# A change to a kernel

A Trainium2 kernel in Tile. Each change is traced through the code before it is run; then its result is given, and at the end why.

## The inputs

The reference program's inputs, by name, type and shape:

~~~text
x: float32 [64, 128, 128]
ctx_768: float32 [64, 77, 96]
L0_xattn_w_q: float32 [128, 1024]
L0_xattn_w_kv: float32 [96, 2048]
L0_xattn_w_out: float32 [1024, 128]
L0_xattn_b_out: float32 [128]
L0_ffn_router_w: float32 [8, 128]
L0_ffn_w1: float32 [8, 176, 128]
L0_ffn_w2: float32 [8, 128, 176]
L0_ffn_w3: float32 [8, 176, 128]
L0_ffn_sw1: float32 [176, 128]
L0_ffn_sw2: float32 [128, 176]
L0_ffn_sw3: float32 [176, 128]
~~~

## The kernel

This version passes the check below.

~~~python
from contextlib import ExitStack
import concourse.bass as bass
import concourse.tile as tile
from concourse import mybir
from concourse._compat import with_exitstack
from concourse.masks import make_identity
F32 = mybir.dt.float32
BF16 = mybir.dt.bfloat16
I32 = mybir.dt.int32
AF = mybir.ActivationFunctionType
ALU = mybir.AluOpType
AX = mybir.AxisListType
B, NQ, D = 64, 128, 128
NKV, DC = 77, 96
KP = 96
NH, HD = 16, 64
INNER = NH * HD
NT = NH * KP // 128
E, I = 8, 176
IR = I - 128
HI = 64 + IR
W1, W3, WR, W2F, W2R, WALL = 0, 128, 256, 256 + HI, 384 + HI, 512 + HI
G = 4
NG = B // G
SETS = (7, 5, 3)
QUAD = 4
def n_quads(n):
    return -(-(2 * n * G * NQ // 128 + E - 1) // QUAD)
T = G * NQ
TK = G * NKV
EPS = 1e-5
AHEAD = 2
NAT = 3
NHR = 3
NX1 = 3
DW = D + 2
NOWHERE = 1e6
LEAST = 2.0**-126
SCALE = HD ** -0.5
@with_exitstack
def xattn_moe_kernel(
    ctx: ExitStack,
    tc: tile.TileContext,
    x: bass.AP,
    ctxT: bass.AP,
    wqT: bass.AP,
    wkT: bass.AP,
    wvT: bass.AP,
    w_out: bass.AP,
    b_out: bass.AP,
    rwT: bass.AP,
    wx: bass.AP,
    wsh: bass.AP,
    out: bass.AP,
):
    nc = tc.nc
    PSUM = bass.MemoryType.PSUM
    const = ctx.enter_context(tc.tile_pool(name="const", bufs=1))
    grp = ctx.enter_context(tc.tile_pool(name="grp", bufs=2))
    dram = ctx.enter_context(tc.tile_pool(name="dram", bufs=1, space=bass.MemoryType.DRAM))
    small = ctx.enter_context(tc.tile_pool(name="small", bufs=3))
    ps_s = ctx.enter_context(tc.tile_pool(name="ps_s", bufs=1, space=PSUM))
    ps_g = ctx.enter_context(tc.tile_pool(name="ps_g", bufs=6, space=PSUM))
    fold = tc.alloc_tile_pool(name="fold", bufs=1)
    wqT_sb = fold.tile([HD, NH, D], F32, name="wqT_sb")
    wkT_sb = fold.tile([HD, NH, DC], F32, name="wkT_sb")
    wvT_sb = fold.tile([HD, NH, DC], F32, name="wvT_sb")
    wo_sb = fold.tile([HD, NH, D], F32, name="wo_sb")
    nc.sync.dma_start(out=wkT_sb, in_=wkT.rearrange("(h p) d -> p h d", p=HD))
    nc.scalar.dma_start(out=wqT_sb, in_=wqT.rearrange("(h p) d -> p h d", p=HD))
    def load_inputs(g):
        xg = grp.tile([128, G, D], F32, tag="xg", name=f"xg_{g}", bufs=2)
        nc.sync.dma_start(out=xg, in_=x[g * G : (g + 1) * G].rearrange("b t d -> t b d"))
        cT = grp.tile([DC, G, KP], F32, tag="cT", name=f"cT_{g}", bufs=3)
        nc.sync.dma_start(out=cT, in_=ctxT[:, g * G : (g + 1) * G, :])
        return xg, cT
    inputs = {0: load_inputs(0)}
    nc.scalar.dma_start(out=wvT_sb, in_=wvT.rearrange("(h p) d -> p h d", p=HD))
    nc.sync.dma_start(out=wo_sb, in_=w_out.rearrange("(h p) d -> p h d", p=HD))
    bo_sb = const.tile([128, D], F32, name="bo_sb")
    rw_sb = const.tile([D, E], F32, name="rw_sb")
    wsh_sb = const.tile([128, WALL], F32, name="wsh_sb")
    nc.scalar.dma_start(out=bo_sb, in_=b_out.rearrange("(o d) -> o d", o=1).broadcast_to([128, D]))
    nc.sync.dma_start(out=rw_sb, in_=rwT)
    nc.sync.dma_start(out=wsh_sb, in_=wsh)
    ident = const.tile([128, 128], F32, name="ident")
    make_identity(nc, ident)
    mhalf = const.tile([128, G], F32, name="mhalf")
    nc.gpsimd.memset(mhalf, -0.5)
    ats = []
    for i in range(NAT):
        a = const.tile([128, 8, KP], F32, name=f"at_{i}")
        nc.gpsimd.memset(a, 0.0)
        ats.append(a)
    most = max(SETS)
    rows = most * T + 128
    nb = QUAD * n_quads(most)
    rank = const.tile([128, G, E], F32, name="rank")
    upto = const.tile([128, E, E], F32, name="upto")
    first_row = const.tile([128, E], F32, name="first_row")
    block_no = const.tile([128, nb], F32, name="block_no")
    block_row = const.tile([128, nb], F32, name="block_row")
    ones = const.tile([128, 128], BF16, name="ones")
    before = const.tile([128, 128], BF16, name="before")
    dest = const.tile([128, most, 2 * G], F32, name="dest")
    spare = const.tile([128, nb], F32, name="spare")
    hrs = [const.tile([128, T], F32, name=f"hr_{i}") for i in range(NHR)]
    nobody = const.tile([128, DW], F32, name="nobody")
    def iota(to, pattern, base, step):
        nc.gpsimd.iota(to, pattern, base=base, channel_multiplier=step, allow_small_or_imprecise_dtypes=True)
    def more_constants():
        for e in range(E):
            nc.gpsimd.memset(rank[:, :, e : e + 1], float(E - e))
        nc.gpsimd.memset(upto, 0.0)
        for e in range(E):
            nc.gpsimd.memset(upto[:, e, : e + 1], 1.0)
            nc.gpsimd.memset(first_row[:, e : e + 1], float(e * rows))
        iota(block_no, [[1, nb]], 0, 0)
        iota(block_row, [[128, nb]], 0, 0)
        nc.gpsimd.memset(ones, 1.0)
        nc.gpsimd.affine_select(before, ones, [[1, 128]], ALU.is_gt, 0.0, base=0, channel_multiplier=-1)
        iota(dest, [[2 * T, most], [1, 2 * G]], 0, 2 * G)
        iota(spare, [[128, nb]], most * 2 * T, 1)
        for h in hrs:
            nc.gpsimd.memset(h, 0.0)
        nc.gpsimd.memset(nobody, 0.0)
        nc.gpsimd.memset(nobody[:, D : D + 1], NOWHERE)
        for to in sent:
            nc.sync.dma_start(out=to[E * rows :, :], in_=nobody)
    sent = [dram.tile([E * rows + 128, DW], F32, name=f"sent_{i}") for i in range(len(SETS))]
    answers = [dram.tile([most * 2 * T + nb * 128, D], F32, name=f"answers_{i}") for i in range(len(SETS))]
    parked = [dram.tile([128, G, D], F32, name=f"parked_{g}") for g in range(NG)]
    wkq_sb = const.tile([DC, NH, D], F32, name="wkq_sb")
    wvo_sb = const.tile([DC, NH, D], F32, name="wvo_sb")
    def bank(name, p=128):
        return ps_g.tile([128, 512], F32, tag="g", name=name)[:p]
    def fold_weights(dst, left, right, name):
        for q in range(NH // 4):
            pw = bank(f"{name}_{q}", DC)
            for k in range(4):
                h = 4 * q + k
                nc.tensor.matmul(pw[:, k * D : (k + 1) * D], left[:, h, :], right[:, h, :], start=True, stop=True)
            to = dst[:, 4 * q : 4 * q + 4, :].rearrange("p h d -> p (h d)")
            if q % 2 == 0:
                nc.scalar.copy(to, pw)
            else:
                nc.vector.tensor_copy(to, pw)
    fold_weights(wkq_sb, wkT_sb, wqT_sb, "pwq")
    fold_weights(wvo_sb, wvT_sb, wo_sb, "pwv")
    fold.release()
    bat = ctx.enter_context(tc.tile_pool(name="bat", bufs=2))
    ffn = ctx.enter_context(tc.tile_pool(name="ffn", bufs=2))
    per_set = ctx.enter_context(tc.tile_pool(name="per_set", bufs=2))
    class Norm:
        def __init__(self, name, src):
            self.name, self.src = name, src
        def stats(self):
            st = small.tile([128, G, 6], F32, tag="st", name=f"st_{self.name}")
            self.mv = small.tile([128, G, 2], F32, tag="mv", name=f"mv_{self.name}")
            for b in range(G):
                nc.vector.bn_stats(st[:, b, :], self.src[:, b, :])
            for b in range(G):
                nc.vector.bn_aggr(self.mv[:, b, :], st[:, b, :])
            ve = small.tile([128, G], F32, tag="ve", name=f"ve_{self.name}")
            nc.vector.tensor_scalar(ve, self.mv[:, :, 1], EPS, None, ALU.add)
            self.rs = small.tile([128, G], F32, tag="rs", name=f"rs_{self.name}")
            nc.gpsimd.tensor_tensor(self.rs, ve, mhalf, ALU.pow)
        def scale(self, to):
            self.to = to
            for b in range(G):
                nc.vector.tensor_scalar(
                    to[:, b, :], self.src[:, b, :], self.mv[:, b, 0:1], self.rs[:, b : b + 1], ALU.subtract, ALU.mult
                )
        def transposed(self, tag):
            pt = bank(f"pxT_{self.name}")
            for b in range(G):
                nc.tensor.transpose(pt[:, b * 128 : (b + 1) * 128], self.to[:, b, :], ident)
            xT = grp.tile([D, T], F32, tag=tag, name=f"{tag}_{self.name}")
            nc.scalar.copy(xT, pt)
            return xT
    def over_keys(a):
        return a.rearrange("p r (j o) -> p r j o", o=1).broadcast_to([128, 2, 4, NKV])
    class Attention:
        def __init__(self, g):
            self.g = g
            self.xg, self.cT = inputs.pop(g)
            self.norm = Norm(f"a{g}", self.xg)
            self.kx = grp.tile([D, NH, TK], F32, tag="kx", name=f"kx_{g}")
            self.vo, self.aT, self.at = {}, {}, {}
        def normed(self):
            xn = grp.tile([128, G, D], F32, tag="xn", name=f"xn_{self.g}", bufs=1)
            self.norm.scale(xn)
        def transpose(self):
            self.xnT = self.norm.transposed("xnT")
        def residual(self):
            self.x1 = grp.tile([128, G, D], F32, tag="x1", name=f"x1_{self.g}", bufs=NX1)
            nc.gpsimd.tensor_tensor(
                self.x1, self.xg, bo_sb.rearrange("p (o d) -> p o d", o=1).broadcast_to([128, G, D]), ALU.add
            )
        def keys(self, h):
            pk = bank(f"pk_{self.g}_{h}")
            nc.tensor.matmul(
                pk[:, :TK].rearrange("p (b k) -> p b k", k=NKV),
                wkq_sb[:, h, :],
                self.cT[:, :, :NKV],
                start=True,
                stop=True,
            )
            nc.scalar.copy(self.kx[:, h, :], pk[:, :TK])
        def scores(self, b, t):
            n = f"{self.g}_{b}_{t}"
            ts, ks = slice(b * NQ, (b + 1) * NQ), slice(b * NKV, (b + 1) * NKV)
            ps = ps_s.tile([128, 2, 512], F32, tag="s", name=f"ps_{n}")
            for r in range(2):
                h = 8 * t + 4 * r
                nc.tensor.matmul(
                    ps[:, r, : 4 * NKV].rearrange("p (j k) -> p j k", k=NKV),
                    self.xnT[:, ts],
                    self.kx[:, h : h + 4, ks],
                    start=True,
                    stop=True,
                )
            sc = ps[:, :, : 4 * NKV].rearrange("p r (j k) -> p r j k", k=NKV)
            mx = small.tile([128, 2, 4], F32, tag="mx", name=f"mx_{n}")
            nc.vector.tensor_reduce(mx, sc, AX.X, ALU.max)
            full = ats[(2 * (self.g * G + b) + t) % NAT]
            at = full.rearrange("p (r j) k -> p r j k", r=2)[:, :, :, :NKV]
            nc.vector.tensor_tensor(at, sc, over_keys(mx), ALU.subtract)
            self.at[b, t] = full
        def exps(self, b, t):
            at = self.at[b, t].rearrange("p (r j) k -> p r j k", r=2)[:, :, :, :NKV]
            nc.scalar.activation(at, at, AF.Exp, scale=SCALE)
        def weights(self, b, t):
            n = f"{self.g}_{b}_{t}"
            at = self.at[b, t].rearrange("p (r j) k -> p r j k", r=2)[:, :, :, :NKV]
            sm = small.tile([128, 2, 4], F32, tag="sm", name=f"sm_{n}")
            nc.vector.tensor_reduce(sm, at, AX.X, ALU.add)
            ri = small.tile([128, 2, 4], F32, tag="ri", name=f"ri_{n}")
            nc.vector.reciprocal(ri, sm)
            nc.gpsimd.tensor_tensor(at, at, over_keys(ri), ALU.mult)
        def values(self, b):
            self.vo[b] = vo = bat.tile([128, NT, D], F32, tag="vo", name=f"vo_{self.g}_{b}")
            for i in range(3):
                pv = bank(f"pv_{self.g}_{b}_{i}")
                for r in range(4):
                    h, k = divmod(4 * i + r, 3)
                    nc.tensor.matmul(
                        pv[r * 32 : (r + 1) * 32],
                        self.cT[:, b, 32 * k : 32 * (k + 1)],
                        wvo_sb[:, h::4, :],
                        start=True,
                        stop=True,
                    )
                dst = vo[:, i::3, :]
                src = pv.rearrange("p (m d) -> p m d", d=D)
                if i == 1:
                    nc.vector.tensor_copy(dst, src)
                else:
                    nc.scalar.copy(dst, src)
        def transposes(self, b, t):
            n = f"{self.g}_{b}_{t}"
            if t == 0:
                self.aT[b] = bat.tile([128, NT, NQ], F32, tag="aT", name=f"aT_{self.g}_{b}")
            aT = self.aT[b]
            keys = self.at.pop((b, t)).rearrange("p h k -> p (h k)")
            for i, m in enumerate((4, 2)):
                pa = bank(f"pa_{n}_{i}")
                for j in range(m):
                    c = 512 * i + 128 * j
                    nc.tensor.transpose(pa[:, j * NQ : (j + 1) * NQ], keys[:, c : c + 128], ident)
                dst = aT[:, 6 * t + 4 * i : 6 * t + 4 * i + m, :].rearrange("p m q -> p (m q)")
                nc.scalar.copy(dst, pa[:, : m * NQ])
        def out(self, b):
            vo, aT = self.vo.pop(b), self.aT.pop(b)
            py = bank(f"py_{self.g}_{b}")
            for m in range(NT):
                nc.tensor.matmul(py[:, :D], aT[:, m, :], vo[:, m, :], start=(m == 0), stop=(m == NT - 1))
            nc.vector.tensor_tensor(self.x1[:, b, :], py[:, :D], self.x1[:, b, :], ALU.add)
    def wide(a, shape):
        return a.rearrange("p (b o) -> p b o", o=1).broadcast_to(shape)
    def tops(a, shape):
        return a.rearrange("p (o e) -> p o e", o=1).broadcast_to(shape)
    class Set:
        def __init__(self, i, start):
            self.i, self.start, self.n = i, start, SETS[i]
            self.quads = n_quads(self.n)
            self.count = None
            self.scatters = []
            self.answered = []
    hr_no = [0]
    def gated(name, up):
        p1 = bank(f"p1_{name}")
        up(p1, W1, 128)
        p3 = bank(f"p3_{name}")
        up(p3, W3, 128)
        a = ffn.tile([128, T], F32, tag="a", name=f"a_{name}")
        nc.scalar.activation(a, p1, AF.Tanh, scale=0.5)
        u = ffn.tile([128, T], F32, tag="u", name=f"u_{name}")
        nc.vector.scalar_tensor_tensor(u, a, 1.0, p1, ALU.add, ALU.mult)
        h = ffn.tile([128, T], F32, tag="h", name=f"h_{name}", bufs=3)
        nc.vector.tensor_tensor(h, u, p3, ALU.mult)
        return h
    def gated_rest(name, up):
        pr = bank(f"ph_{name}")
        up(pr, WR, HI)
        a = ffn.tile([128, T], F32, tag="a", name=f"ar_{name}")
        nc.scalar.activation(a[:IR], pr[:IR], AF.Tanh, scale=0.5)
        u = ffn.tile([128, T], F32, tag="u", name=f"ur_{name}")
        nc.vector.scalar_tensor_tensor(u[64:HI], a[:IR], 1.0, pr[:IR], ALU.add, ALU.mult)
        hr = hrs[hr_no[0] % NHR]
        hr_no[0] += 1
        nc.vector.tensor_tensor(hr[:IR], u[64:HI], pr[64:HI], ALU.mult)
        return hr
    class Router:
        def __init__(self, g, st, x1):
            self.g, self.st, self.x1 = g, st, x1
            self.j = g - st.start if st else None
            self.norm = Norm(f"f{g}", x1)
        def t3(self, tag):
            return small.tile([128, G, E], F32, tag=tag, name=f"{tag}_{self.g}", bufs=1)
        def t2(self, tag):
            return small.tile([128, G], F32, tag=tag, name=f"{tag}_{self.g}", bufs=1)
        def stats(self):
            self.norm.stats()
        def normed(self):
            self.pay = grp.tile([128, 2, G, DW], F32, tag="pay", name=f"pay_{self.g}", bufs=1)
            self.norm.scale(self.pay[:, 0, :, :D])
        def transpose(self):
            self.x2T = self.norm.transposed("x2T")
            nc.scalar.copy(self.pay[:, 1, :, :D], self.pay[:, 0, :, :D])
        def logits(self):
            pl = bank(f"pl_{self.g}")
            for b in range(G):
                nc.tensor.matmul(
                    pl[:, b * E : (b + 1) * E], self.x2T[:, b * NQ : (b + 1) * NQ], rw_sb, start=True, stop=True
                )
            self.lg = lg = self.t3("lg")
            nc.vector.tensor_copy(lg.rearrange("p b e -> p (b e)"), pl[:, : G * E])
            m = self.t2("gm")
            nc.vector.tensor_reduce(m, lg, AX.X, ALU.max)
            self.sc = sc = self.t3("gsc")
            nc.vector.tensor_tensor(sc, lg, wide(m, sc.shape), ALU.subtract)
            nc.scalar.activation(sc, sc, AF.Exp)
        def first_max(self, src, k):
            mk = self.t2(f"gm{k}")
            nc.vector.tensor_reduce(mk, src, AX.X, ALU.max)
            eq = self.t3(f"geq{k}")
            nc.vector.tensor_tensor(eq, src, wide(mk, src.shape), ALU.is_equal)
            nc.vector.tensor_tensor(eq, eq, rank, ALU.mult)
            ik = self.t2(f"gi{k}")
            nc.vector.tensor_reduce(ik, eq, AX.X, ALU.max)
            nc.vector.tensor_tensor(self.oh[:, k], eq, wide(ik, src.shape), ALU.is_equal)
        def choose(self):
            sc = self.sc
            s = self.t2("gs")
            nc.vector.tensor_reduce(s, sc, AX.X, ALU.add)
            ri = self.t2("gri")
            nc.vector.reciprocal(ri, s)
            nc.vector.tensor_tensor(sc, sc, wide(ri, sc.shape), ALU.mult)
            nc.vector.scalar_tensor_tensor(sc, sc, LEAST, sc, ALU.is_ge, ALU.mult)
            self.oh = small.tile([128, 2, G, E], F32, tag="oh", name=f"oh_{self.g}", bufs=1)
            self.first_max(sc, 0)
            rest = self.t3("grest")
            nc.vector.scalar_tensor_tensor(rest, self.oh[:, 0], -2.0, sc, ALU.mult, ALU.add)
            self.first_max(rest, 1)
        def place(self):
            st, g, j, oh = self.st, self.g, self.j, self.oh
            sel = small.tile([128, G, E], BF16, tag="sel", name=f"sel_{g}", bufs=2)
            nc.vector.tensor_tensor(sel, oh[:, 0], oh[:, 1], ALU.add)
            pr = bank(f"pr_{g}")[:, : G * E]
            nc.tensor.matmul(pr, before, sel.rearrange("p b e -> p (b e)"), start=True, stop=False)
            if j:
                nc.tensor.matmul(
                    pr.rearrange("p (b e) -> p b e", e=E), ones, tops(st.count, [128, G, E]), start=False, stop=False
                )
            for k in range(1, G):
                nc.tensor.matmul(
                    pr[:, k * E :],
                    ones,
                    sel[:, : G - k, :].rearrange("p b e -> p (b e)"),
                    start=False,
                    stop=(k == G - 1),
                )
            at = self.t3("place")
            nc.vector.tensor_tensor(
                at, pr.rearrange("p (b e) -> p b e", e=E), tops(first_row, [128, G, E]), ALU.add
            )
            pos = small.tile([128, 2 * G], F32, tag="pos", name=f"pos_{g}", bufs=1)
            for src, to, by in ((at, pos, 1.0), (self.lg, self.pay[:, :, :, D + 1].rearrange("p c b -> p c b"), 0.5)):
                m = small.tile([128, 2, G, E], F32, tag="picked", name=f"picked_{g}", bufs=2)
                for k in range(2):
                    nc.vector.scalar_tensor_tensor(m[:, k], oh[:, k], by, src, ALU.mult, ALU.mult)
                if to is pos:
                    nc.vector.tensor_reduce(pos, m.rearrange("p c b e -> p (c b) e"), AX.X, ALU.add)
                else:
                    nc.vector.tensor_reduce(to, m, AX.X, ALU.add)
            self.row = small.tile([128, 2 * G], I32, tag="row", name=f"row_{g}", bufs=2)
            nc.vector.tensor_copy(self.row, pos)
            nc.vector.tensor_copy(
                self.pay[:, :, :, D], dest[:, j, :].rearrange("p (c b) -> p c b", c=2)
            )
            count = small.tile([128, E], BF16, tag="count", name=f"count_{g}", bufs=2)
            part = small.tile([128, E], F32, tag="part", name=f"part_{g}", bufs=1)
            nc.vector.tensor_reduce(part, sel.rearrange("p b e -> p e b"), AX.X, ALU.add)
            if j:
                nc.vector.tensor_tensor(count, part, st.count, ALU.add)
            else:
                nc.vector.tensor_copy(count, part)
            st.count = count
        def send(self, c, b):
            st = self.st
            i = c * G + b
            ins = nc.gpsimd.indirect_dma_start(
                out=sent[st.i],
                out_offset=bass.IndirectOffsetOnAxis(ap=self.row[:, i : i + 1], axis=0),
                in_=self.pay[:, c, b, :],
                in_offset=None,
            )
            for other in st.scatters:
                tc.declare_no_dep(ins.ins, other.ins, reason="rows of their own")
            st.scatters.append(ins)
        def up(self, to, c, m):
            nc.tensor.matmul(to[:m], wsh_sb[:, c : c + m], self.x2T, start=True, stop=True)
        def shared_up(self):
            self.h = gated(f"s{self.g}", self.up)
        def shared_rest(self):
            self.hr = gated_rest(f"s{self.g}", self.up)
        def shared_down(self):
            py = bank(f"pf_{self.g}")
            for b in range(G):
                ts = slice(b * NQ, (b + 1) * NQ)
                nc.tensor.matmul(py[:, ts], self.h[:, ts], wsh_sb[:, W2F:W2R], start=True, stop=False)
                nc.tensor.matmul(py[:, ts], self.hr[:, ts], wsh_sb[:, W2R:], start=False, stop=True)
            x1f = self.x1.rearrange("p b d -> p (b d)")
            nc.vector.scalar_tensor_tensor(x1f, py, 0.5, x1f, ALU.mult, ALU.add)
        def park(self):
            nc.sync.dma_start(out=parked[self.g], in_=self.x1)
    class Dense(Router):
        def __init__(self, g, st, x1):
            super().__init__(g, st, x1)
            self.w, self.he, self.hre = {}, {}, {}
        def gates(self):
            sel = self.t3("place")
            nc.vector.tensor_tensor(sel, self.oh[:, 0], self.oh[:, 1], ALU.add)
            self.gate = self.t3("gate")
            nc.vector.scalar_tensor_tensor(self.gate, self.lg, 0.5, sel, ALU.mult, ALU.mult)
        def load(self, e):
            self.w[e] = ffn.tile([128, WALL], F32, tag="w", name=f"w_d{e}", bufs=3 * QUAD)
            nc.sync.dma_start(out=self.w[e], in_=wx[e * 128 : (e + 1) * 128, :])
        def up_of(self, e):
            def up(to, c, m):
                nc.tensor.matmul(to[:m], self.w[e][:, c : c + m], self.x2T, start=True, stop=True)
            return up
        def first(self, e):
            self.he[e] = gated(f"d{e}", self.up_of(e))
        def rest(self, e):
            self.hre[e] = gated_rest(f"d{e}", self.up_of(e))
        def down(self, e):
            py = bank(f"pd_{e}")
            for b in range(G):
                ts = slice(b * NQ, (b + 1) * NQ)
                nc.tensor.matmul(py[:, ts], self.he[e][:, ts], self.w[e][:, W2F:W2R], start=True, stop=False)
                nc.tensor.matmul(py[:, ts], self.hre[e][:, ts], self.w[e][:, W2R:], start=False, stop=True)
            for b in range(G):
                nc.vector.scalar_tensor_tensor(
                    self.x1[:, b, :],
                    py[:, b * NQ : (b + 1) * NQ],
                    self.gate[:, b, e : e + 1],
                    self.x1[:, b, :],
                    ALU.mult,
                    ALU.add,
                )
                if e == E - 1:
                    nc.sync.dma_start(out=out[self.g * G + b], in_=self.x1[:, b, :])
    def values(a, most):
        return nc.values_load_multi_w_load_instructions(
            a,
            engines=[mybir.EngineType.SP],
            min_val=0,
            max_val=most,
            skip_runtime_bounds_check_because="counts and tables lie in this range whatever the inputs",
        )[1]
    def tables(st):
        n = st.i
        nq = QUAD * st.quads
        pc = bank(f"pc_{n}")[:, :E]
        nc.tensor.matmul(pc, ones, st.count, start=True, stop=True)
        def t(tag, *shape):
            return small.tile([128, *shape], F32, tag=tag, name=f"{tag}_{n}", bufs=1)
        cnt = t("cnt", E)
        nc.vector.tensor_copy(cnt, pc)
        end = small.tile([128, E], I32, tag="end", name=f"end_{n}", bufs=1)
        nc.vector.tensor_tensor(end, cnt, first_row, ALU.add)
        ends = values(end[0:1, : E // 2], E * rows - 128) + values(end[0:1, E // 2 :], E * rows - 128)
        for r0 in ends:
            ins = nc.sync.dma_start(out=sent[n][bass.ds(r0, 128), :], in_=nobody)
            for other in st.scatters:
                tc.declare_no_dep(ins.ins, other.ins, reason="rows of their own")
            st.scatters.append(ins)
        nj = st.n * G
        c1 = t("c1", E, nj)
        nc.vector.tensor_tensor(c1, wide(cnt, c1.shape), tops(block_row[:, :nj], c1.shape), ALU.is_gt)
        blocks = t("blocks", E)
        nc.vector.tensor_reduce(blocks, c1, AX.X, ALU.add)
        c2 = t("c2", E, E)
        nc.vector.tensor_tensor(c2, upto, tops(blocks, c2.shape), ALU.mult)
        last = t("last", E)
        nc.vector.tensor_reduce(last, c2, AX.X, ALU.add)
        c3 = t("c3", nq, E)
        nc.vector.tensor_tensor(c3, wide(block_no[:, :nq], c3.shape), tops(last, c3.shape), ALU.is_ge)
        ex = t("ex", nq)
        nc.vector.tensor_reduce(ex, c3, AX.X, ALU.add)
        nc.vector.tensor_tensor(c3, c3, tops(blocks, c3.shape), ALU.mult)
        done = t("done", nq)
        nc.vector.tensor_reduce(done, c3, AX.X, ALU.add)
        r = t("r", nq)
        nc.vector.scalar_tensor_tensor(r, done, -128.0, block_row[:, :nq], ALU.mult, ALU.add)
        nc.vector.scalar_tensor_tensor(r, ex, float(rows), r, ALU.mult, ALU.add)
        st.from_row = per_set.tile([128, nq], I32, tag="from_row", name=f"from_row_{n}")
        nc.vector.tensor_scalar(st.from_row, r, float(E * rows), None, ALU.min)
        st.w_row = per_set.tile([128, nq], I32, tag="w_row", name=f"w_row_{n}")
        nc.vector.tensor_scalar(st.w_row, ex, float(E - 1), 128.0, ALU.min, ALU.mult)
    class Quad:
        def __init__(self, st, q):
            self.st, self.q, self.name = st, q, f"{st.i}_{q}"
        def load(self):
            st = self.st
            self.w = []
            self.xb = ffn.tile([128, QUAD, DW], F32, tag="xb", name=f"xb_{self.name}", bufs=4)
            first = slice(QUAD * self.q, QUAD * (self.q + 1))
            froms = values(st.from_row[0:1, first], E * rows)
            wrows = values(st.w_row[0:1, first], (E - 1) * 128)
            for j in range(QUAD):
                w = ffn.tile([128, WALL], F32, tag="w", name=f"w_{self.name}_{j}", bufs=3 * QUAD)
                ins = nc.sync.dma_start(out=self.xb[:, j, :], in_=sent[st.i][bass.ds(froms[j], 128), :])
                for other in st.scatters:
                    tc.add_manual_dep(
                        ins.ins,
                        other.ins.name,
                        mybir.DependencyInfo(mybir.DependencyClass.Sync, mybir.DependencyReason.DATA),
                        reason="rows of this block",
                    )
                nc.sync.dma_start(out=w, in_=wx[bass.ds(wrows[j], 128), :])
                self.w.append(w)
        def transpose(self):
            pt = bank(f"pt_{self.name}")
            for j in range(QUAD):
                nc.tensor.transpose(pt[:, j * 128 : (j + 1) * 128], self.xb[:, j, :D], ident)
            self.xT = ffn.tile([D, T], F32, tag="xT", name=f"xT_{self.name}")
            nc.scalar.copy(self.xT, pt)
            self.to = small.tile([128, QUAD], I32, tag="to", name=f"to_{self.name}")
            nc.vector.tensor_tensor(
                self.to, self.xb[:, :, D], spare[:, QUAD * self.q : QUAD * (self.q + 1)], ALU.min
            )
        def up(self, to, c, m):
            for j in range(QUAD):
                ts = slice(j * 128, (j + 1) * 128)
                nc.tensor.matmul(to[:m, ts], self.w[j][:, c : c + m], self.xT[:, ts], start=True, stop=True)
        def first(self):
            self.h = gated(self.name, self.up)
        def rest(self):
            self.hr = gated_rest(self.name, self.up)
        def down(self):
            py = bank(f"pq_{self.name}")
            for j in range(QUAD):
                ts = slice(j * 128, (j + 1) * 128)
                nc.tensor.matmul(py[:, ts], self.h[:, ts], self.w[j][:, W2F:W2R], start=True, stop=False)
                nc.tensor.matmul(py[:, ts], self.hr[:, ts], self.w[j][:, W2R:], start=False, stop=True)
            self.y = ffn.tile([128, QUAD, D], F32, tag="y", name=f"y_{self.name}")
            for j in range(QUAD):
                nc.scalar.mul(self.y[:, j, :], py[:, j * 128 : (j + 1) * 128], self.xb[:, j, D + 1 : D + 2])
        def answer(self, j):
            st = self.st
            ins = nc.gpsimd.indirect_dma_start(
                out=answers[st.i],
                out_offset=bass.IndirectOffsetOnAxis(ap=self.to[:, j : j + 1], axis=0),
                in_=self.y[:, j, :],
                in_offset=None,
            )
            for other in st.answered:
                tc.declare_no_dep(ins.ins, other.ins, reason="rows of their own")
            st.answered.append(ins)
    class Combine:
        def __init__(self, st, j):
            self.st, self.j = st, j
        def load(self):
            st, j = self.st, self.j
            self.ya = ffn.tile([128, 3, G, D], F32, tag="ya", name=f"ya_{st.i}_{j}")
            nc.sync.dma_start(out=self.ya[:, 0], in_=parked[st.start + j])
            nc.sync.dma_start(
                out=self.ya[:, 1:].rearrange("p c b d -> p (c b) d"),
                in_=answers[st.i][j * 2 * T : (j + 1) * 2 * T, :].rearrange("(p k) d -> p k d", p=128),
            )
        def add(self):
            for c in range(1, 3):
                nc.vector.tensor_tensor(self.ya[:, 0], self.ya[:, 0], self.ya[:, c], ALU.add)
        def store(self):
            g = self.st.start + self.j
            nc.sync.dma_start(out=out[g * G : (g + 1) * G].rearrange("b t d -> t b d"), in_=self.ya[:, 0])
    units = [(g, b, t) for g in range(NG) for b in range(G) for t in range(2)]
    plan = {}
    def at(when, *steps):
        plan.setdefault(when, []).extend(steps)
    atts = {}
    routers = {}
    sets = []
    def attention_of(g):
        if g not in atts:
            atts[g] = Attention(g)
        return atts[g]
    def prepare(g, k):
        a = attention_of(g)
        if k < 8:
            a.keys(2 * k)
            a.keys(2 * k + 1)
        elif k == 8:
            a.norm.stats()
            a.residual()
        elif k == 9:
            a.normed()
        elif k == 10:
            a.transpose()
    def load_group(g):
        inputs[g] = load_inputs(g)
    for g in range(NG):
        p = 16 * g
        if g + 1 < NG:
            if g + 2 < NG:
                at(p + 3, lambda g=g: load_group(g + 2))
            for k, when in enumerate((0, 1, 3, 4, 5, 7, 8, 9)):
                at(p + when, lambda g=g, k=k: prepare(g + 1, k))
            at(p + 2, lambda g=g: prepare(g + 1, 8))
            at(p + 4, lambda g=g: prepare(g + 1, 9))
            at(p + 6, lambda g=g: prepare(g + 1, 10))
    def route(g, step, *args):
        if g not in routers:
            st = next((s for s in sets if s.start <= g < s.start + s.n), None)
            routers[g] = (Router if st else Dense)(g, st, atts[g].x1)
        getattr(routers[g], step)(*args)
    def routing(g, p, *steps):
        for k, step in steps:
            at(p + k, lambda step=step: route(g, step))
    g = 0
    for i, n in enumerate(SETS):
        sets.append(Set(i, g))
        g += n
    assert g == NG - 1
    for g in range(NG):
        p = 16 * (g + 1)
        routing(g, p, (0, "stats"), (1, "normed"), (2, "transpose"), (3, "logits"), (4, "choose"))
    for st in sets:
        for g in range(st.start, st.start + st.n):
            p = 16 * (g + 1)
            routing(g, p, (6, "place"), (7, "shared_up"), (8, "shared_rest"), (10, "shared_down"), (12, "park"))
            for k in range(4):
                for c in range(2):
                    at(p + 7 + k, lambda g=g, c=c, b=k: routers[g].send(c, b))
        at(p + 7, lambda st=st: tables(st))
        st.ready = p + 14
    end = 16 * NG
    routing(NG - 1, end, (3, "shared_up"), (4, "shared_rest"), (5, "gates"), (5, "shared_down"))
    for e in range(E):
        p = end + 4 + 2 * e
        at(p - 3, lambda e=e: route(NG - 1, "load", e))
        at(p, lambda e=e: route(NG - 1, "first", e))
        at(p + 1, lambda e=e: route(NG - 1, "rest", e))
        at(p + 2, lambda e=e: route(NG - 1, "down", e))
    for st, after in zip(sets, sets[1:] + [None]):
        until = after.ready - 4 if after else end + 10
        for q in range(st.quads):
            quad = Quad(st, q)
            p = st.ready + (until - st.ready) * q // (st.quads - 1)
            at(p - 3, quad.load)
            at(p, quad.transpose)
            at(p + 1, quad.first)
            at(p + 2, quad.rest)
            at(p + 3, quad.down)
            for j in range(QUAD):
                at(p + 4 + j // 2, lambda quad=quad, j=j: quad.answer(j))
        for j in range(st.n):
            c = Combine(st, j)
            at(p + 7 + 2 * j, c.load)
            at(p + 10 + 2 * j, c.add)
            at(p + 11 + 2 * j, c.store)
    def run(when):
        for step in plan.pop(when, ()):
            step()
    def unit(k):
        g, b, t = units[k]
        return attention_of(g), b, t
    for k in (0, 1, 2, 3, 8, 4, 5, 9, 6, 7, 10):
        prepare(0, k)
    if NG > 1:
        load_group(1)
    for k in range(AHEAD):
        a, b, t = unit(k)
        a.scores(b, t)
        a.exps(b, t)
        a.weights(b, t)
        if k == 0:
            more_constants()
    for k in range(len(units) + 1):
        ahead = unit(k + AHEAD) if k + AHEAD < len(units) else None
        if ahead:
            ahead[0].scores(*ahead[1:])
        if k and k % 2 == 0:
            a, b, t = unit(k - 1)
            a.out(b)
        if k == len(units):
            break
        run(2 * k)
        a, b, t = unit(k)
        a.transposes(b, t)
        if ahead:
            ahead[0].exps(*ahead[1:])
        if t == 1:
            a.values(b)
        run(2 * k + 1)
        if ahead:
            ahead[0].weights(*ahead[1:])
    while plan:
        run(min(plan))
    last = {}
    for ins in list(nc.cur_bb.bb.instructions):
        before_it = last.get(ins.engine)
        if before_it is not None:
            tc.add_manual_dep(
                ins,
                before_it.name,
                mybir.DependencyInfo(mybir.DependencyClass.NoSync, mybir.DependencyReason.DATA),
                reason="program order",
            )
        last[ins.engine] = ins
def _laid_out(inputs):
    import numpy as np
    a = {k: np.asarray(v) for k, v in inputs.items()}
    f = np.float32
    def packed(w1, w3, w2):
        w = np.zeros((128, WALL), f)
        w[:, W1:W3] = w1[:128].T
        w[:, W3:WR] = w3[:128].T
        w[:, WR : WR + IR] = w1[128:].T
        w[:, WR + 64 : W2F] = w3[128:].T
        w[:, W2F:W2R] = w2[:, :128].T
        w[:IR, W2R:] = w2[:, 128:].T
        return w
    w1, w2, w3 = (a[f"L0_ffn_w{n}"] for n in (1, 2, 3))
    return {
        "x": a["x"],
        "ctxT": np.pad(a["ctx_768"].transpose(2, 0, 1), ((0, 0), (0, 0), (0, KP - NKV))),
        "wqT": a["L0_xattn_w_q"].T,
        "wkT": a["L0_xattn_w_kv"][:, :INNER].T,
        "wvT": a["L0_xattn_w_kv"][:, INNER:].T,
        "w_out": a["L0_xattn_w_out"],
        "b_out": a["L0_xattn_b_out"],
        "rwT": a["L0_ffn_router_w"].T,
        "wx": np.concatenate([packed(w1[e], w3[e], w2[e]) for e in range(E)]),
        "wsh": packed(a["L0_ffn_sw1"], a["L0_ffn_sw3"], a["L0_ffn_sw2"]),
    }
def kernel(**inputs):
    import numpy as _np
    import concourse.bacc as _bacc
    import concourse.tile as _tile
    from concourse.bass_utils import run_bass_kernel_spmd as _run
    nc = _bacc.Bacc("TRN2", target_bir_lowering=False, num_devices=1)
    arrays, args = {}, []
    for name, v in _laid_out(inputs).items():
        v = _np.ascontiguousarray(v)
        arrays[f"in_{name}_dram"] = v
        args.append(nc.dram_tensor(f"in_{name}_dram", v.shape, mybir.dt.from_np(v.dtype), kind="ExternalInput").ap())
    out = nc.dram_tensor("out_0_dram", (B, NQ, D), F32, kind="ExternalOutput").ap()
    with _tile.TileContext(nc) as tc:
        xattn_moe_kernel(tc, *args, out)
    r = _run(nc, [arrays], core_ids=[0])
    return r.results[0]["out_0_dram"]
~~~

## The check

Each version is built for the chip and then run in the instruction-level simulator with its race detector on. The run must end, and the outputs must be finite and agree with the reference within bounds. A version can fail by a data race, a semaphore race, a deadlock, NaN or inf, wrong values, a read of memory that it has not written, or a refusal by the build. The simulator fills memory that was never written with NaN and refuses most reads of bytes that still belong to an earlier tile. Tile gives a tile its slot at its first write; tiles of one tag take their slots in the order in which the code first writes them, while other ready work may be reordered; a deadlock over slots is found when the kernel is built.

## Change 1, to the kernel above

~~~diff
--- before.py
+++ after.py
@@ -167,9 +167,15 @@
             nc.gpsimd.tensor_tensor(self.rs, ve, mhalf, ALU.pow)
         def scale(self, to):
             self.to = to
+            shift = small.tile([128, G], F32, tag="shift", name=f"shift_{self.name}")
+            nc.vector.scalar_tensor_tensor(shift, self.mv[:, :, 0], -1.0, self.rs, ALU.mult, ALU.mult)
             for b in range(G):
-                nc.vector.tensor_scalar(
-                    to[:, b, :], self.src[:, b, :], self.mv[:, b, 0:1], self.rs[:, b : b + 1], ALU.subtract, ALU.mult
+                nc.scalar.activation(
+                    to[:, b, :],
+                    self.src[:, b, :],
+                    AF.Identity,
+                    scale=self.rs[:, b : b + 1],
+                    bias=shift[:, b : b + 1],
                 )
         def transposed(self, tag):
             pt = bank(f"pxT_{self.name}")
@@ -253,10 +259,7 @@
                     )
                 dst = vo[:, i::3, :]
                 src = pv.rearrange("p (m d) -> p m d", d=D)
-                if i == 1:
-                    nc.vector.tensor_copy(dst, src)
-                else:
-                    nc.scalar.copy(dst, src)
+                nc.scalar.copy(dst, src)
         def transposes(self, b, t):
             n = f"{self.g}_{b}_{t}"
             if t == 0:
@@ -360,8 +363,9 @@
             nc.vector.scalar_tensor_tensor(sc, sc, LEAST, sc, ALU.is_ge, ALU.mult)
             self.oh = small.tile([128, 2, G, E], F32, tag="oh", name=f"oh_{self.g}", bufs=1)
             self.first_max(sc, 0)
+        def choose_second(self):
             rest = self.t3("grest")
-            nc.vector.scalar_tensor_tensor(rest, self.oh[:, 0], -2.0, sc, ALU.mult, ALU.add)
+            nc.vector.scalar_tensor_tensor(rest, self.oh[:, 0], -2.0, self.sc, ALU.mult, ALU.add)
             self.first_max(rest, 1)
         def place(self):
             st, g, j, oh = self.st, self.g, self.j, self.oh
@@ -627,11 +631,11 @@
         if g + 1 < NG:
             if g + 2 < NG:
                 at(p + 3, lambda g=g: load_group(g + 2))
-            for k, when in enumerate((0, 1, 3, 4, 5, 7, 8, 9)):
+            for k, when in enumerate((0, 1, 2, 3, 4, 5, 7, 8)):
                 at(p + when, lambda g=g, k=k: prepare(g + 1, k))
-            at(p + 2, lambda g=g: prepare(g + 1, 8))
-            at(p + 4, lambda g=g: prepare(g + 1, 9))
-            at(p + 6, lambda g=g: prepare(g + 1, 10))
+            at(p + 8, lambda g=g: prepare(g + 1, 8))
+            at(p + 9, lambda g=g: prepare(g + 1, 9))
+            at(p + 10, lambda g=g: prepare(g + 1, 10))
     def route(g, step, *args):
         if g not in routers:
             st = next((s for s in sets if s.start <= g < s.start + s.n), None)
@@ -647,24 +651,24 @@
     assert g == NG - 1
     for g in range(NG):
         p = 16 * (g + 1)
-        routing(g, p, (0, "stats"), (1, "normed"), (2, "transpose"), (3, "logits"), (4, "choose"))
+        routing(g, p, (0, "stats"), (1, "normed"), (2, "transpose"), (3, "logits"), (4, "choose"), (5, "choose_second"))
     for st in sets:
         for g in range(st.start, st.start + st.n):
             p = 16 * (g + 1)
-            routing(g, p, (6, "place"), (7, "shared_up"), (8, "shared_rest"), (10, "shared_down"), (12, "park"))
+            routing(g, p, (7, "place"), (11, "shared_up"), (12, "shared_rest"), (14, "shared_down"), (17, "park"))
             for k in range(4):
                 for c in range(2):
-                    at(p + 7 + k, lambda g=g, c=c, b=k: routers[g].send(c, b))
-        at(p + 7, lambda st=st: tables(st))
-        st.ready = p + 14
+                    at(p + 8 + k, lambda g=g, c=c, b=k: routers[g].send(c, b))
+        at(p + 9, lambda st=st: tables(st))
+        st.ready = p + 15
     end = 16 * NG
-    routing(NG - 1, end, (3, "shared_up"), (4, "shared_rest"), (5, "gates"), (5, "shared_down"))
+    routing(NG - 1, end, (3, "shared_up"), (4, "shared_rest"), (6, "gates"), (6, "shared_down"))
     for e in range(E):
-        p = end + 4 + 2 * e
+        p = end + 5 + 2 * e
         at(p - 3, lambda e=e: route(NG - 1, "load", e))
         at(p, lambda e=e: route(NG - 1, "first", e))
         at(p + 1, lambda e=e: route(NG - 1, "rest", e))
-        at(p + 2, lambda e=e: route(NG - 1, "down", e))
+        at(p + 3, lambda e=e: route(NG - 1, "down", e))
     for st, after in zip(sets, sets[1:] + [None]):
         until = after.ready - 4 if after else end + 10
         for q in range(st.quads):
@@ -674,14 +678,14 @@
             at(p, quad.transpose)
             at(p + 1, quad.first)
             at(p + 2, quad.rest)
-            at(p + 3, quad.down)
+            at(p + 4, quad.down)
             for j in range(QUAD):
-                at(p + 4 + j // 2, lambda quad=quad, j=j: quad.answer(j))
+                at(p + 5 + j // 2, lambda quad=quad, j=j: quad.answer(j))
         for j in range(st.n):
             c = Combine(st, j)
-            at(p + 7 + 2 * j, c.load)
-            at(p + 10 + 2 * j, c.add)
-            at(p + 11 + 2 * j, c.store)
+            at(p + 8 + 2 * j, c.load)
+            at(p + 11 + 2 * j, c.add)
+            at(p + 12 + 2 * j, c.store)
     def run(when):
         for step in plan.pop(when, ()):
             step()
~~~

### Trace

**Step 1. Hunks.**
- `Norm.scale`: new tile `shift` (pool small, 3 bufs). The subtract/multiply moves from VectorE to ScalarE `Identity`.
- `values`: the i == 1 evacuation moves to ScalarE.
- `choose` is split, with `choose_second` at offset 5.
- `prepare` offsets move: keys 0,1,2,3,4,5,7,8, then stats/residual 8, normed 9, transpose 10.
- Routing: place 7, shared_up 11, shared_rest 12, shared_down 14, park 17, sends 8..11, tables 9, ready p+15.
- Dense group: base end+5, gates and shared_down at end+6, down at p+3.
- Quads: down p+4, answers p+5 and p+6. Combine steps are one later.

Tags whose lifetimes move include x1, h, xb, y, w, plus the ring `hrs`.

**Step 2. Norm on ScalarE.** With scale = rs and bias = -mean*rs, the result is rs*x - mean*rs, the same normalisation. The Trainium skill (ScalarE: Activation LUTs) states out = func(scale*in + bias), with [128,1] pointer operands allowed. `shift` is [128,4]. `self.mv` and `self.rs` are written in `stats`, which runs before `normed` in both users (8 then 9; 0 then 1). For group 0 the order 8, ..., 9 also holds. `shift` goes through normal tile tracking. Legal.

**Step 3. `values`.** The source is a 4-byte PSUM bank and the destination is SBUF `vo[:, i::3, :]`. The same call form already served i = 0 and 2. Nothing is lost.

**Step 4. Second choice.** `self.sc` is set in `logits` and changed in place in `choose`. `self.oh` is made in `choose`. `choose_second` runs at 5, before place at 7. For the last group, gates run at 262 and choose_second at 261. Closed.

**Step 5. Is attention ready in time?** Scores of unit 8(g+1) are issued before run(16g+12). Keys end at 16g+8 and the transpose comes at 16g+10. In time.

**Step 6. x1, three buffers.** x1_g is last read by park at 16(g+1)+17 = 16(g+2)+1. x1_{g+3} is first written at 16(g+2)+8. Seven steps remain. pay_g is read through p+11 and rewritten at p+17. Neither runs short.

**Step 7. Scatters before quad loads?** Sends end at p+11 and tables run at p+9. The first quad load is at ready-3 = p+12, so `st.scatters` is complete when the manual dependencies are added.

**Step 8. Quad times.** `n_quads` gives 16, 12 and 8.
- Set 0: ready 127, until 203, spacing about 5.
- Set 1: ready 207, until 251, spacing exactly 4.
- Set 2 (last group 14, p = 240): ready 255, until 266. Its p is 255 + 11q//7 = 255, 256, 258, 259, 261, 262, 264, 266.

For set 2:
- loads (p-3): 252, 253, 255, 256, 258, 259, 261, 263
- first (p+1): 256, 257, 259, 260, 262, 263, 265, 267
- down (p+4): 259, 260, 262, 263, 265, 266, 268, 270

Dense e, with p = 261+2e: loads 258, 260, 262...; first 261, 263, 265...; rest 262, 264...; down 264, 266....
Steps at one time run in registration order: routing, then dense, then quads by q.

**Step 9. Is `hrs` overwritten before its down?** Rests run Q0(257), Q1(258), S15(260), Q2(260), Q3(261), E0(262), Q4(263), E1(264), Q5(264), E2(266), Q6(266). Each reuses the entry of the rest three earlier:
- E0 follows S15's down at 262, as routing comes first.
- Q4 follows Q2's down (262), and E1 follows Q3's down (263).
- Q5 follows E0's down at 264, as dense is registered first.
- Q6 follows E1's down at 266 for the same reason.

No stale hr.

**Step 10. h, three buffers.** At 261, S15, Q2 and Q3 are live and E0 asks for a fourth. VectorE stalls there. The first release is the shared_down matmuls at 262 on TensorE, which need hr_S15 (written at 260) and a free bank. Held banks are about p3_d0, ph of Q3 and pt of Q4, out of six. The release does not depend on the stalled write, so this is a stall and no cycle.

**Step 11. w, 12 buffers.** A quad takes four from load to down. A dense expert takes one. The closing loop adds "program order" edges per engine, so SP issues loads in code order and TensorE issues matmuls in code order.

Allocation order is Q0, Q1, Q2 (12, after set 1's last down at 255), then:
- Q3 (256): four slots of Q0, free after down 259.
- e0 (258): one slot of Q1, free after down 260.
- Q4 (258): three of Q1, and its fourth from Q2, free after down 262.
- Q5 (259): three of Q2, and its fourth from Q3, free after down 263.
- e1 (260): one more.

Can Q4 proceed? Its transpose at 261 needs all four xb slices. Slice 3 is issued before w3, so w0..w2 suffice. Its first at 262 follows Q2's down at 262. Q5's transpose at 262 also follows Q2's down. Both move.

**Step 12. e1.** `first(1)` at 263 reads `self.w[1]`. Its load comes on SP after Q5's w3. Through e1 the tag needs 6*4 + 2 = 26 tiles. Downs issued on TensorE before `first(1)` are Q0, Q1 and Q2, so at most 12 + 12 = 24 tiles can have had slots. The next releases are Q3's down, at 263 but registered after the dense step, and E0's down at 264. Both sit behind `first(1)` on TensorE.

The chain is: TensorE `first(1)` waits for w_d1; SP's w_d1 load waits behind Q5's w3, which waits for a slot; the slot comes from Q3's down; that down waits behind `first(1)`. This is a cycle.

**Step 13. Count tested on the earlier schedule.** There, set 2's p was 254, 255, 257, 259, 260, 262..., and dense p = 260+2e. e1 loaded at 259, ahead of Q5's load at 259, so 5*4 + 2 = 22 tiles were needed at `first(1)` (262). Downs of Q0 (257), Q1 (258), Q2 (260) and E0 (262, registered first) had freed 13, allowing 25. That schedule fits, so the count agrees with the passing code.

**Step 14. Other places.** xb (4): Q4's load waits for Q0's down at 259, which needs no later SP work. y (2): y_Q2 at 262 follows Q0's answers at 260 and 261. Combine loads start at 274, after the last answers at 272 and park at 257. None is worse.

**Step 15. Weighing.** Arithmetic, operand legality and `hrs` rotation hold. The w cycle does not depend on timing: it follows from fixed SP and TensorE orders and 12 slots against 26 tiles with only 12 releases ahead. The forecast is a slot deadlock, expected at build.

Verdict before the run: it deadlocks (chance of passing: 4 in 100).

### Result

The version deadlocked.

~~~text
DeadlockException: Deadlock detected!
Tile w_2_5_3_11850 (needed by I-11852, InstDMACopy from kernel.py::547) is waiting for a slot of tag 'w' of pool 'ffn' (bufs=12); all of that tag's slots are held by w_2_3_0_11646, w_2_3_1_11649, w_2_3_2_11652, w_2_3_3_11655, w_2_4_0_11746, w_2_4_1_11749, w_2_4_2_11752, w_2_4_3_11755, w_2_5_0_11841, w_2_5_1_11844, w_2_5_2_11847, w_d0_11706.
If the tiles on a line above must be live at the same time, raise bufs= for their tag or give some of them another tag.
  line 776, in kernel: with _tile.TileContext(nc) as tc:
~~~

## Trying a fix

Step 12 found it: the message's waiting `w_2_5_3` is Q5's `w3`. All 12 slots are held: four each by Q3 and Q4, three by Q5, one by `w_d0`. Expert 1 must load before Q5, and block rows before weights, so Q5's transpose needs no further slot.

~~~diff
--- before.py
+++ after.py
@@ -536,5 +536,4 @@
             wrows = values(st.w_row[0:1, first], (E - 1) * 128)
             for j in range(QUAD):
-                w = ffn.tile([128, WALL], F32, tag="w", name=f"w_{self.name}_{j}", bufs=3 * QUAD)
                 ins = nc.sync.dma_start(out=self.xb[:, j, :], in_=sent[st.i][bass.ds(froms[j], 128), :])
                 for other in st.scatters:
@@ -545,4 +544,6 @@
                         reason="rows of this block",
                     )
+            for j in range(QUAD):
+                w = ffn.tile([128, WALL], F32, tag="w", name=f"w_{self.name}_{j}", bufs=3 * QUAD)
                 nc.sync.dma_start(out=w, in_=wx[bass.ds(wrows[j], 128), :])
                 self.w.append(w)
@@ -666,5 +667,5 @@
     for e in range(E):
         p = end + 5 + 2 * e
-        at(p - 3, lambda e=e: route(NG - 1, "load", e))
+        at(p - 4, lambda e=e: route(NG - 1, "load", e))
         at(p, lambda e=e: route(NG - 1, "first", e))
         at(p + 1, lambda e=e: route(NG - 1, "rest", e))
~~~

At `first(1)` 22 tiles are needed and 24 allowed. Q5's transpose needs 22, with 24 allowed; under the old row order it would need 25. Later, Q5's first needs 26 of 28, Q6's transpose 27 of 29, expert 2 27 of 29, Q6's first 31 of 33. No buffer is added, so space is unchanged. The remaining risk is another tag or bank stall that this deadlock hid, though the counts for `h`, `y`, `to` and `xb` close. Chance of passing: 85 in 100.

The patched version passed the check.

The pass confirms that the two moves together end the deadlock and that no later deadlock was hidden; neither was run alone, nor the patched version on a chip. It cures the fault. It puts the expert loads back at the times of the original kernel and keeps every other delay of the change. Each quad's weights now queue behind all four row loads. "Expert 1 must load before Q5" is too strong: a release ahead of `first(1)`, such as quad 3's down, would also end this cycle. With the loads otherwise left as in change 1, `first(2)` would then need 31 tiles against 29, so that move alone would not be enough by the count.

## Why change 1 failed

Only TensorE reads `w`, and its order is pinned, so a load is safe only if the `w` tiles requested up to it do not exceed the slots plus the releases issued on TensorE before the load's first consumer. The order comes from the closing "program order" edges and, within one time, from registration. Before the change, expert 1 loaded ahead of quad 5 and the downs came one step earlier, which left room.

On a chip. The build stops while the instructions are being ordered, so no program exists and nothing reaches a chip.

The trace in hindsight. The forecast was right, and step 12 decided it. Step 11 had already put the missing slot with quad 3.

The patched version leaves every down where the change put it, so step 10's case for `h` stays in it: expert 0 still asks for a fourth buffer at 261, and the pass agrees that this is a stall and no cycle. The patched version also keeps the Norm, `choose_second` and combine changes that the trace judged legal.

Step 11's count for quad 5's transpose holds for its own load order, with 24 tiles against 24. It had no slack, which is why moving expert 1's load alone would not have been enough by the count.

To carry over. When a schedule edit delays the step that frees a shared tile tag, or changes the order of the loads, and per-engine program order is pinned, count the tiles requested up to each load against bufs plus the releases that do not wait behind that load's first consumer. Include the registration order of steps placed at the same time.
